# A change to a kernel

A Trainium2 kernel in raw Bass. Each change is traced through the code before it is run; then its result is given, and at the end why.

## The inputs

From the reference program:

~~~python
kernel_name = 'mk_gps_d2_gnn_r8_21a7ee'
~~~

The reference program's inputs, by name, type and shape:

~~~text
x: float32 [1250, 512]
src: int32 [20000]
dst: int32 [20000]
edge_attr_8: float32 [20000, 8]
L0_gnn_ln_g: float32 [512]
L0_gnn_ln_b: float32 [512]
L0_gnn_Wq: float32 [512, 512]
L0_gnn_bq: float32 [512]
L0_gnn_Wk: float32 [512, 512]
L0_gnn_bk: float32 [512]
L0_gnn_Wv: float32 [512, 512]
L0_gnn_bv: float32 [512]
L0_gnn_W1: float32 [512, 512]
L0_gnn_b1: float32 [512]
L0_gnn_W2: float32 [512, 512]
L0_gnn_b2: float32 [512]
L0_mix_Wqkv: float32 [1536, 512]
L0_mix_Wout: float32 [512, 512]
L0_mix_bout: float32 [512]
L0_ffn_Wg: float32 [512, 8]
L0_ffn_bg: float32 [8]
L0_ffn_W1: float32 [8, 512, 256]
L0_ffn_b1: float32 [8, 256]
L0_ffn_W2: float32 [8, 256, 512]
L0_ffn_b2: float32 [8, 512]
L1_gnn_W1l: float32 [512, 512]
L1_gnn_b1l: float32 [512]
L1_gnn_W1r: float32 [512, 512]
L1_gnn_W2l: float32 [512, 512]
L1_gnn_b2l: float32 [512]
L1_gnn_W2r: float32 [512, 512]
L1_gnn_ln1_w: float32 [512]
L1_gnn_ln1_b: float32 [512]
L1_gnn_ln2_w: float32 [512]
L1_gnn_ln2_b: float32 [512]
L1_mix_Wq: float32 [512, 512]
L1_mix_Wk: float32 [512, 512]
L1_mix_Wv: float32 [512, 512]
L1_mix_Wo: float32 [512, 512]
L1_mix_bo: float32 [512]
L1_mix_proj: float32 [266, 64]
L1_ffn_Wg: float32 [512, 16]
L1_ffn_bg: float32 [16]
L1_ffn_We: float32 [16, 512, 512]
L1_ffn_be: float32 [16, 512]
~~~

## The kernel

This version passes the check below. Parts that the changes do not touch are left out, as marked.

~~~python
from collections import namedtuple
from contextlib import ExitStack
import concourse.bass as bass
from concourse import mybir
import numpy as np
P = 128
N = 1250
D = 512
E = 20000
H = 8
HD = D // H
NT = 10
NP = NT * P
LAST = N - (NT - 1) * P
# ... lines 15 to 23 left out
M = 266
# ... lines 25 to 27 left out
SCALE = float(HD) ** -0.5
# ... lines 29 to 39 left out
def constants():
# ... lines 41 to 54 left out
    c[:, 648:650] = (i[:, None] // HD) == np.arange(2)[None, :]
    c[:, 656:784] = (i[:, None] // HD) == (i[None, :] // HD)
# ... lines 57 to 59 left out
class Build:
# ... lines 61 to 63 left out
    def over(self, name, new, shape, dt=F32, words=0):
        return self.nc.alloc_sbuf_tensor_at(f"s{self.stage}_{new}", shape, dt, offset=self.where[name] + 4 * words)
# ... lines 66 to 80 left out
    def semaphore(self, name):
        self.held.append(self.nc.alloc_semaphore(name))
# ... lines 83 to 90 left out
class Filler:
    def __init__(self, pe, banks, full, free):
        self.pe, self.banks, self.full, self.free, self.n = pe, banks, full, free, 0
    def take(self):
        n, k = self.n, len(self.banks)
        self.n += 1
        if n >= k:
            self.pe.wait_ge(self.free, n - k + 1)
        return self.banks[n % k]
    def done(self, ins):
        ins.then_inc(self.full, 1)
class Emptier:
    def __init__(self, eng, banks, full, free):
        self.eng, self.banks, self.full, self.free, self.n = eng, banks, full, free, 0
    def take(self):
        self.n += 1
        self.eng.wait_ge(self.full, self.n)
        return self.banks[(self.n - 1) % len(self.banks)]
    def done(self, ins):
        ins.then_inc(self.free, 1)
    def all_done(self):
        self.eng.wait_ge(self.free, self.n)
def product(nc, dst, lhs, rhs, first=True, last=True):
    for i, (x, y) in enumerate(zip(lhs, rhs)):
# ... lines 115 to 123 left out
    dst = fill.take()
    for t in range(nt):
        last = nc.tensor.transpose(dst[:, t * P:(t + 1) * P], rows[:, t0 + t, c * P:(c + 1) * P], ident)
    fill.done(last)
class Norm:
# ... lines 129 to 149 left out
    def apply(self, out, rows, t):
        return self.nc.scalar.activation(out[:, t, :], rows[:, t, :], ACT.Identity, scale=self.ln[:, 1, t:t + 1],
                                         bias=self.ln[:, 2, t:t + 1])
class RowNorm:
# ... lines 154 to 170 left out
    def apply(self, act, out, rows, n):
        act.wait_ge(self.ready_sem, n + 1)
        return self.nc.scalar.activation(out, rows, ACT.Identity, scale=self.ln[:, n % 4, 2:3], bias=self.ln[:, n % 4, 3:4])
# ... lines 174 to 177 left out
def prepare(b, top):
# ... lines 179 to 183 left out
    b.cols = psb("cols", [P, 28])
# ... lines 185 to 200 left out
    with ExitStack() as ctx:
# ... lines 202 to 211 left out
        pad = b.over("xn_rows", "pad", [P, ST // 4, RW])
# ... lines 213 to 217 left out
        lnb = b.over("hist", "lnb", [P, KC, P])
# ... lines 219 to 221 left out
        bias = sb("bias", [P, 2, D])
# ... lines 223 to 226 left out
        before = sb("before", [EP, EP], BF16)
        picks = [sb(f"pick{i}", [EP, 3, WB]) for i in range(2)]
        hilo = b.over("pick0", "hilo", [EP, 2, ET], I32)
# ... lines 230 to 233 left out
        bank = [ps(f"bank{i}", [P, D]) for i in range(8)]
# ... lines 235 to 246 left out
        def _(sp):
# ... lines 248 to 253 left out
            sp.dma_start(b.cols[:, :], a["c_cols"]).then_inc(s.gb_in, 16)
# ... lines 255 to 260 left out
            sp.dma_start(bias[:, 0, :], bcast(a[PROJ[0][1]])).then_inc(w_in[0], 16)
# ... lines 262 to 264 left out
            sp.dma_start(bias[:, 1, :], bcast(a[PROJ[1][1]])).then_inc(w_in[1], 16)
            for i in range(3):
                for j in range(NT):
                    n = i * NT + j
                    sp.wait_ge(s.kv_sb, n + 1)
                    if n == NT - 1:
                        sp.dma_start(w[0][:, :, :], row_chunks(a[PROJ[2][0]])).then_inc(w_in[2], 16)
                        sp.dma_start(bias[:, 0, :], bcast(a[PROJ[2][1]])).then_inc(w_in[2], 16)
# ... lines 273 to 295 left out
        def _(act):
            n = [0]
            def take():
                n[0] += 1
                act.wait_ge(s.tp, n[0])
                return bank[(n[0] - 1) % 4]
# ... lines 302 to 316 left out
            for t in range(NT):
                nc.scalar.activation(xn[:, t, :], b.R0[:, t, :], ACT.Identity, scale=ln[:, 1, t:t + 1],
                                     bias=ln[:, 2, t:t + 1]).then_inc(s.xn, 1)
            act.wait_ge(s.gb_in, 16)
            for t0, nt in GRP:
                for c in range(KC):
                    src = take()
                    cols = slice(t0 * P, (t0 + nt) * P)
                    nc.scalar.activation(xgT[:, c, cols], src[:, 0:nt * P], ACT.Copy, scale=b.cols[:, c:c + 1])
                    nc.scalar.activation(b.xnT[:, c, cols], src[:, 0:nt * P], ACT.Copy).then_inc(s.tp_free, 1)
        @block.vector
        def _(dve):
# ... lines 329 to 336 left out
            for part in range(4):
                t = slice(part * QT, (part + 1) * QT)
# ... lines 339 to 404 left out
            def project(i, t):
# ... lines 406 to 408 left out
                if t < 0:
                    dve.wait_ge(w_in[i], 32)
                    v.tensor_tensor(bias[:, i % 2, :], src[:, :], bias[:, i % 2, :], ALU.add).then_inc(s.mm_free, 1)
# ... lines 412 to 416 left out
                v.scalar_tensor_tensor(out=kvs[:, j % 4, :], in0=src[:, :], scalar=ln[:, 4, t:t + 1],
                                       in1=bias[:, i % 2, :], op0=ALU.mult, op1=ALU.add).then_inc(s.kv_sb, 1)
# ... lines 419 to 427 left out
            v.tensor_copy(lnb[:, :, :], b.cols[:, KC:2 * KC].unsqueeze(2).broadcast_to([P, KC, P])).then_inc(s.lnb, 1)
# ... lines 429 to 440 left out
            def take():
                n[0] += 1
                if n[0] > 4:
                    pe.wait_ge(s.tp_free, n[0] - 4)
                return bank[(n[0] - 1) % 4]
# ... lines 446 to 504 left out
def linear_attention(b, top):
    nc, a, cst = b.nc, b.a, b.cst
    ident = cst[:, 0:128]
    with ExitStack() as ctx:
        sb, ps, s = b.tools(ctx, "fa fa_free fd fd_free kmax kexp qsub qexp qn v_in krow qT_in ctx_in cv ca "
# ... lines 510 to 523 left out
        oh_hi = b.over("krow", "dst_hi", [P, ET * HB], BF16)
        oh_lo = b.over("krow", "dst_lo", [P, ET, LB], BF16, ET * HB // 2)
# ... lines 526 to 531 left out
        bank = [ps(f"bank{i}", [P, D]) for i in range(8)]
# ... lines 533 to 553 left out
        def _(pe):
# ... lines 555 to 614 left out
            for m in range(KC):
                pe.wait_ge(s.ctx_in, m + 1)
# ... lines 617 to 622 left out
        def _(act):
# ... lines 624 to 635 left out
            for m in range(KC):
                act.wait_ge(s.kmax, m + 1)
                nc.scalar.activation(kT[:, m, 0:N], kT[:, m, 0:N], ACT.Exp, bias=nmax[:, m:m + 1],
                                     accum_out=ksum[:, m:m + 1]).then_inc(s.kexp, 1)
            for t in range(NT):
                act.wait_ge(s.qsub, t + 1)
                nc.scalar.activation(q[:, t, :], q[:, t, :], ACT.Exp).then_inc(s.qexp, 1)
# ... lines 643 to 660 left out
        def _(dve):
# ... lines 662 to 674 left out
            each = lambda x: x.unsqueeze(2).broadcast_to([P, H, HD])
# ... lines 676 to 694 left out
            for m in range(KC):
                dve.wait_ge(s.fd, NT + m + 1)
                nc.vector.scalar_tensor_tensor(out=cx[:, m, :], in0=bank[4 + (NT + m) % 4][:, 0:P], scalar=rsum[:, m:m + 1],
                                               in1=cst[:, 656:784], op0=ALU.mult, op1=ALU.mult).then_inc(s.ctx_in, 1)
# ... lines 699 to 816 left out
def edge_softmax(b, top):
    nc, cst = b.nc, b.cst
    G = ST // 16
    with ExitStack() as ctx:
# ... lines 821 to 826 left out
        T = sb("T", [P, G, P])
# ... lines 828 to 835 left out
        bank = [ps(f"sb{i}", [P, D]) for i in range(8)]
# ... lines 837 to 917 left out
        def _(act):
# ... lines 919 to 924 left out
            nc.scalar.activation(W[:, :, :], W[:, :, :], ACT.Exp).then_inc(s.tpw, 1)
            act.wait_ge(s.tpw, 1)
def edge_sums(b, top):
    nc = b.nc
    with ExitStack() as ctx:
# ... lines 930 to 932 left out
        made, used, oh_s = (s.made0, s.made1), (s.used0, s.used1), (s.oh0, s.oh1)
# ... lines 934 to 962 left out
        def _(dve):
            link = chain(dve, s.cv)
            nc.vector.memset(zeros[:, :], 0.0).then_inc(s.zeroed, 1)
            def split(k):
                part = slice(k * PART, (k + 1) * PART)
# ... lines 968 to 973 left out
            for t in range(ST):
# ... lines 975 to 977 left out
                if u:
                    dve.wait_ge(used[i], u)
# ... lines 980 to 983 left out
                nc.vector.tensor_tensor(vw[i][:, :].rearrange("p (h d) -> p h d", h=H),
                                        vbuf[t % VB][:, :].rearrange("p (h d) -> p h d", h=H),
                                        W[:, t, :].unsqueeze(2).broadcast_to([P, H, HD]), ALU.mult).then_inc(made[i], 1)
        @block.tensor
        def _(pe):
            pe.wait_ge(s.zeroed, 1)
            at = bounds(b, pe)
            for j in range(NT):
# ... lines 992 to 997 left out
                with pe.Fori(at[j], at[j + 1]) as u:
                    for i in range(2):
# ... lines 1000 to 1007 left out
                        nc.tensor.matmul(V[:, :], ohf[i][:, :], vw[i][:, :], start=False, stop=False,
                                         skip_group_check=True).then_inc(used[i], 1)
# ... lines 1010 to 1028 left out
def attention_out(b, top):
    nc, a = b.nc, b.a
    ident = b.cst[:, 0:128]
    with ExitStack() as ctx:
# ... lines 1033 to 1035 left out
        bias = sb("bias", [P, 2, D])
        rden = sb("rden", [P, NT, H])
        norm = Norm(nc, sb, "x1")
        bank = [ps(f"bank{i}", [P, D]) for i in range(8)]
# ... lines 1040 to 1042 left out
        def _(sp):
# ... lines 1044 to 1046 left out
            sp.dma_start(bias[:, 0, :], bcast(a["L0_gnn_b2"])).then_inc(s.b_in, 16)
            sp.dma_start(bias[:, 1, :], bcast(a["L0_mix_bout"])).then_inc(s.b_in, 16)
        @block.gpsimd
        def _(pool):
            link = chain(pool, s.cp)
            pool.wait_ge(s.b_in, 32)
            link(nc.gpsimd.tensor_tensor(bias[:, 0, :], bias[:, 0, :], bias[:, 1, :], ALU.add))
            for t in range(NT):
                nc.gpsimd.tensor_tensor(R0[:, t, :], R0[:, t, :], bias[:, 0, :], ALU.add).then_inc(s.biased, 1)
        @block.vector
        def _(dve):
# ... lines 1058 to 1063 left out
            for t in range(NT):
                v.tensor_tensor(vals[:, t, :].rearrange("p (h d) -> p h d", h=H), vals[:, t, :].rearrange("p (h d) -> p h d", h=H),
                                rden[:, t, :].unsqueeze(2).broadcast_to([P, H, HD]), ALU.mult).then_inc(s.normed, 1)
            full = Emptier(dve, bank[4:], s.fd, s.fd_free)
# ... lines 1068 to 1075 left out
        def _(act):
            full = Emptier(act, bank[:4], s.fa, s.fa_free)
# ... lines 1078 to 1083 left out
            for m in range(KC):
                for c0, cw in CH:
                    src = full.take()
                    full.done(nc.scalar.activation(hT[:, m, c0:c0 + cw], src[:, 0:cw], ACT.Identity,
                                                   bias=b.cols[:, 8 + m:9 + m]))
# ... lines 1089 to 1100 left out
        def _(pe):
            fa = Filler(pe, bank[:4], s.fa, s.fa_free)
            fd = Filler(pe, bank[4:], s.fd, s.fd_free)
# ... lines 1104 to 1121 left out
def experts0(b, top):
    nc, a, cst = b.nc, b.a, b.cst
    ident = cst[:, 0:128]
    with ExitStack() as ctx:
# ... lines 1126 to 1142 left out
        bank = [ps(f"bank{i}", [P, D]) for i in range(8)]
        R0, xT = b.R0, b.xnT
        xh, xl = b.over("vals", "xh", [P, KC, NP], F32R), b.over("xnT", "xl", [P, KC, NP], F32R)
# ... lines 1146 to 1172 left out
        def _(pe):
            fa = Filler(pe, bank[:3], s.fa, s.fa_free)
            fd = Filler(pe, bank[3:], s.fd, s.fd_free)
# ... lines 1176 to 1191 left out
            for n, (e, i) in enumerate(ITEMS):
# ... lines 1193 to 1211 left out
        def _(act):
            full = Emptier(act, bank[:3], s.fa, s.fa_free)
# ... lines 1214 to 1216 left out
            nc.scalar.activation(pr[:, :, :], lg[:, :, :], ACT.Exp).then_inc(s.exp_s, 1)
# ... lines 1218 to 1224 left out
            for k in range(2 * len(ITEMS)):
# ... lines 1226 to 1230 left out
                full.done(nc.scalar.activation(g[k % 3][:, 0:cw], src[:, 0:cw], ACT.Gelu_apprx_tanh,
                                               bias=b.cols[:, 12 + 2 * e + k % 2:13 + 2 * e + k % 2]))
# ... lines 1233 to 1236 left out
        def _(dve):
            v = nc.vector
            link = chain(dve, s.cv)
            full = Emptier(dve, bank[3:], s.fd, s.fd_free)
            each = lambda x: x.unsqueeze(2).broadcast_to([P, NT, EXP0])
            col = lambda x: x.broadcast_to([P, NT, EXP0])
            for i, (c0, cw) in enumerate(CH):
# ... lines 1244 to 1277 left out
            for n, (e, i) in enumerate(ITEMS):
# ... lines 1279 to 1295 left out
def sage(b, top):
    nc, a, cst = b.nc, b.a, b.cst
    ident = cst[:, 0:128]
    with ExitStack() as ctx:
# ... lines 1300 to 1308 left out
        bank = [ps(f"bank{i}", [P, D]) for i in range(8)]
        R0, xn, xnT, AT = b.R0, b.vals, b.xnT, b.AT
        A32 = b.over("AT", "A32", [P, NT, NP])
# ... lines 1312 to 1329 left out
        def _(pe):
            fa = Filler(pe, bank[:2], s.fa, s.fa_free)
            fy = Filler(pe, bank[2:5], s.fy, s.fy_free)
            fd = Filler(pe, bank[5:], s.fd, s.fd_free)
# ... lines 1334 to 1363 left out
        def _(act):
            fa = Emptier(act, bank[:2], s.fa, s.fa_free)
            fy = Emptier(act, bank[2:5], s.fy, s.fy_half)
# ... lines 1367 to 1400 left out
        def _(dve):
            v = nc.vector
            link = chain(dve, s.cv)
            fy = Emptier(dve, bank[2:5], s.fy_half, s.fy_free)
            fd = Emptier(dve, bank[5:], s.fd, s.fd_free)
# ... lines 1406 to 1410 left out
                if t == 0:
                    dve.wait_ge(s.b_in, 16 * (layer + 1))
                src = fd.take()
                fd.done(v.tensor_tensor((h, xn)[layer][:, t, :], src[:, :], vec[:, 0, :], ALU.add))
                dve.wait_ge(s.fd_free, fd.n)
                dve.sem_inc(s.z_in, 1)
            for t in range(NT + 3):
                if t < NT:
                    norm.stats(dve, link, R0[:, t, :], t)
                if 1 <= t <= NT:
                    norm.scales(dve, link, t - 1)
                if t >= 3:
                    y_low_and_z(0, t - 3)
            for layer, out in ((0, h), (1, xn)):
                if layer:
                    for t in range(NT):
                        y_low_and_z(1, t)
                dve.wait_ge(s.lnv_in, 32 * (layer + 1))
                for t in range(NT + 3):
                    if t < NT:
                        src = fd.take()
                        fd.done(v.scalar_tensor_tensor(out=out[:, t, :], in0=src[:, :], scalar=rdeg[:, t:t + 1], in1=out[:, t, :],
                                                       op0=ALU.mult, op1=ALU.add))
                        fd.all_done()
                        norm.stats(dve, link, out[:, t, :], NT * (layer + 1) + t)
                    if 1 <= t <= NT:
                        norm.scales(dve, link, NT * (layer + 1) + t - 1)
                    if 2 <= t <= NT + 1:
                        dve.wait_ge(s.hn, layer * NT + t - 1)
                        v.tensor_tensor(out[:, t - 2, :], out[:, t - 2, :], vec[:, 1, :], ALU.mult).then_inc(s.hw, 1)
                    if t >= 3 and layer == 0:
                        dve.wait_ge(s.hb, t - 2)
                        v.scalar_tensor_tensor(out=h[:, t - 3, :], in0=h[:, t - 3, :], scalar=0.0, in1=xn[:, t - 3, :],
                                               op0=ALU.max, op1=ALU.add).then_inc(s.h1, 1)
        @block.gpsimd
        def _(pool):
            for layer, out in ((0, h), (1, xn)):
                pool.wait_ge(s.lnv_in, 32 * (layer + 1))
                for t in range(NT + 1):
                    if t < NT:
                        pool.wait_ge(s.hw, layer * NT + t + 1)
                        nc.gpsimd.tensor_tensor(out[:, t, :], out[:, t, :], vec[:, 2, :], ALU.add).then_inc(s.hb, 1)
                    if t:
                        u = t - 1
                        pool.wait_ge((s.h1, s.hb)[layer], layer * NT + u + 1)
                        if layer:
                            pool.wait_ge(s.mid, u + 1)
                        nc.gpsimd.tensor_tensor(R0[:, u, :], R0[:, u, :], out[:, u, :], ALU.add).then_inc((s.mid, s.x3a)[layer], 1)
def performer(b, top):
    nc, a, cst = b.nc, b.a, b.cst
    ident = cst[:, 0:128]
    EPS = 1e-4
    NORM = float(HD) ** -0.25
    VW = HD + 1
    with ExitStack() as ctx:
        sb, ps, s = b.tools(ctx, "xh xl w_in whs wls p_in p_zero ph pl v_in ones_in bo biased cv "
                                "fs fs_half fs_free fk fk_free sqs sq_used dg_free kin qin "
                                "km km_free gm gx gx_free kbias ek ek_free ekh ekl ctx_in ct ct_half ct_free kb_ps kb_in "
                                "dq dq_free kmx qbias rden scaled tq tq_half tq_free used oq_half oq_free fo fo_free o_in scr")
        T = [P, KC, NP]
        kh, kl = b.over("AT", "kh", T, F32R), b.over("AT", "kl", T, F32R, KC * NP)
        wst = b.over("AT", "wst", [P, KC, D], F32, 2 * KC * NP)
        xh, xl = b.over("vals", "xh", T, F32R), b.over("xnT", "xl", T, F32R)
        VN = NT * H * VW
        sb("v_reg", [P, max(2 * VN, 4 * 3 * D + 2 * 36 * HD)])
        vh, vl = (b.over("v_reg", n, [P, NT, H, VW], F32R, o) for n, o in (("vh", 0), ("vl", VN)))
        qp = [[b.over("v_reg", f"qp{i}{j}", [P, 3, D], F32R, (2 * i + j) * 3 * D) for j in range(2)]
              for i in range(2)]
        cx = [b.over("v_reg", f"cx{j}", [P, 36, HD], F32R, 12 * D + j * 36 * HD) for j in range(2)]
        heads_of = lambda x, cw, i: x[:cw, 12 * i:12 * i + 12, :].rearrange("p (q b) d -> p q b d", b=3)[:, :, 0:3:2, :]
        placed = lambda x, cw, i, h: x[:cw, 12 * i + 3 * (h // 2) + h % 2:12 * i + 3 * (h // 2) + h % 2 + 2, :].rearrange("p b d -> p (b d)")
        for n in ("E0", "E1"):
            sb(n, [P, H * M])
        cT, ks = sb("cT", [P, H, M]), sb("ks", [P, H, M])
        ef, eh, el = ([b.over(r, f"{n}{i}", [P, 4, M], dt, i * 4 * M) for i in range(2)]
                      for r, n, dt in (("E0", "ef", F32), ("E1", "eh", F32R), ("E0", "el", F32R)))
        WH, WL = ([b.over(r, f"{n}{i}", [P, KC, D], F32R) for i, r in enumerate(rs)]
                  for n, rs in (("WH", ("E0", "cT", "E0", "E1")), ("WL", ("E1", "ks", "E1", "cT"))))
        pj = sb("pj", [P, 2, M])
        ph, pl = sb("ph", [P, 2, M], F32R), sb("pl", [P, 2, M], F32R)
# ... lines 1491 to 1496 stand in the diff
        gr = sb("gr", [1, 4])
        ones = sb("ones", [P, P])
        scratch = sb("scratch", [P, M])
        bo = b.over("AT", "bo", [P, D], F32, 2 * KC * NP + KC * D)
        bank = [ps(f"bank{i}", [P, D]) for i in range(8)]
        R0 = b.R0
        valid = lambda t: P if t < NT - 1 else LAST
        GH = [(t0, nt, h) for t0, nt in GRP for h in range(H)]
        block = ctx.enter_context(nc.Block())
        @block.sync
        def _(sp):
            W = ("L1_mix_Wv", "L1_mix_Wk", "L1_mix_Wq", "L1_mix_Wo")
            sp.wait_ge(s.p_zero, 1)
            for i in range(2):
                sp.dma_start(pj[i * HD:(i + 1) * HD, i, :], a["L1_mix_projT"]).then_inc(s.p_in, 16)
            for i in range(4):
                if i:
                    sp.wait_ge(s.wls, i)
                sp.dma_start(wst[:, :, :], row_chunks(a[W[i]])).then_inc(s.w_in, 16)
                if i == 0:
                    sp.dma_start(bo[:, :], bcast(a["L1_mix_bo"])).then_inc(s.bo, 16)
        @block.gpsimd
        def _(pool):
            g = nc.gpsimd
            g.memset(pj[:, :, :], 0.0).then_inc(s.p_zero, 1)
            def split(i):
                pool.wait_ge(s.w_in, 16 * (i + 1))
                g.tensor_copy(WH[i][:, :, :], wst[:, :, :]).then_inc(s.whs, 1)
                pool.wait_ge(s.whs, i + 1)
                g.tensor_tensor(WL[i][:, :, :], wst[:, :, :], WH[i][:, :, :], ALU.subtract).then_inc(s.wls, 1)
            split(0)
            split(1)
            pool.wait_ge(s.p_in, 32)
            g.tensor_copy(ph[:, :, :], pj[:, :, :]).then_inc(s.ph, 1)
            pool.wait_ge(s.ph, 1)
            g.tensor_tensor(pl[:, :, :], pj[:, :, :], ph[:, :, :], ALU.subtract).then_inc(s.pl, 1)
            pool.wait_ge(s.bo, 16)
            for t in range(NT):
                g.tensor_tensor(R0[:, t, :], R0[:, t, :], bo[:, :], ALU.add).then_inc(s.biased, 1)
            pool.wait_ge(s.used, 2 * NT)
            split(2)
            for k, (t0, nt, h) in enumerate(GH):
                for t in range(nt):
                    if t == 0:
                        pool.wait_ge(s.rden, k + 1)
                    g.tensor_scalar(eq[k % 3][:, t, :], eq[k % 3][:, t, :], EPS, rd[:, t0 + t, h:h + 1], ALU.add,
                                    ALU.mult).then_inc(s.scaled, 1)
                if k == 2:
                    split(3)
# ... lines 1546 to 1551 stand in the diff
            dg = Filler(pe, bank[7:8], s.sq_used, s.dg_free)
            def transposed(i, x, nsq):
                pe.wait_ge(s.wls, i + 1)
                dst2 = dg.take()
                def squares(k):
                    m, (c0, cw) = k // len(CH), CH[k % len(CH)]
                    pe.wait_ge(s.sqs, nsq + k + 1)
                    for t in range(cw // P):
                        last = nc.tensor.matmul(dst2[:, (c0 // P + t) * H + 2 * m:(c0 // P + t) * H + 2 * m + 2],
                                                sq[k % 2][:, t * P:(t + 1) * P], cst[:, 648:650], start=True, stop=True)
                    last.then_inc(s.sq_used, 1)
                    return last
                for k in range(KC * len(CH)):
                    m, (c0, cw) = k // len(CH), CH[k % len(CH)]
                    dst = fs.take()
                    fs.done(product3(nc, dst[:, 0:cw], chunks(WH[i], m * P, P), chunks(WL[i], m * P, P),
                                     chunks(xh, c0, cw), chunks(xl, c0, cw)))
                    if k:
                        squares(k - 1)
                squares(KC * len(CH) - 1)
            pe.wait_ge(s.wls, 1)
            pe.wait_ge(s.xl, len(CH))
            for t in range(NT):
                dst = fs.take()
                fs.done(product3(nc, dst[:, :], tile(xh, t), tile(xl, t), chunks(WH[0]), chunks(WL[0])))
            transposed(1, None, 0)
# ... lines 1578 to 1588 stand in the diff
            pe.wait_ge(s.gm, 1)
            dst = gx.take()
            gx.done(nc.tensor.transpose(dst[0:1, 0:P], g1[:, 0:1], ident))
            pe.wait_ge(s.gm, 2)
            dst = gx.take()
            gx.done(nc.tensor.matmul(dst[:, 0:1], ones[0:1, :], gr[:, 0:1], start=True, stop=True))
            pe.wait_ge(s.km_free, km.n)
# ... lines 1596 to 1613 stand in the diff
                        last.then_inc(s.used, 1)
            pe.wait_ge(s.ctx_in, 8)
            pe.wait_ge(s.ek_free, ek.n)
            ct = Filler(pe, bank[0:3], s.ct, s.ct_free)
            for c0, cw in MC:
                dst = ct.take()
                for h in range(H):
                    last = nc.tensor.transpose(dst[:cw, h * HD:(h + 1) * HD], cT[:HD, h, c0:c0 + cw], ident[:HD, :HD])
                ct.done(last)
            kbf = Filler(pe, bank[4:7], s.kb_ps, s.kb_in)
            for h in range(H):
                dst = kbf.take()
                kbf.done(nc.tensor.matmul(dst[:, 0:M], ones[HD:VW, :], cT[HD:VW, h, :], start=True, stop=True))
            pe.wait_ge(s.ct_free, 3)
            dg.n = 0
            transposed(2, None, KC * len(CH))
            pe.wait_ge(s.qin, 1)
            pe.wait_ge(s.fs_free, fs.n)
            pe.wait_ge(s.kb_in, H)
            pe.wait_ge(s.dg_free, 2)
            dq = Filler(pe, bank[0:3], s.dq, s.dq_free)
            tq = Filler(pe, bank[3:6], s.tq, s.tq_free)
            oq = Filler(pe, bank[6:8], s.used, s.oq_free)
            nq = 0
            def dashes(k, tiles):
                if k < len(GH):
                    t0, nt, h = GH[k]
                    for t in tiles[:max(0, nt - tiles[0])]:
                        dst = dq.take()
                        dq.done(dash3(nc, dst[:, 0:M], t0 + t, h))
            for k in range(len(GH) + 3):
                dashes(k, (0, 1, 2))
                if k >= 3:
                    t0, nt, h = GH[k - 3]
                    pe.wait_ge(s.tq_free, 3 * (k - 2))
                    if h % 2 == 0:
                        pair = oq.take()
                    xs = qp[(k - 3) % 2]
                    ops = [(c, x, i, cw) for c, x in ((cx[0], xs[0]), (cx[1], xs[0]), (cx[0], xs[1])) for i, (_, cw) in enumerate(MC)]
                    for n, (c, x, i, cw) in enumerate(ops):
                        last = nc.tensor.matmul(pair[:, 0:nt * P], placed(c, cw, i, h), x[:cw, i, 0:nt * P], start=(h % 2 == 0 and n == 0),
                                                stop=(h % 2 == 1 and n == len(ops) - 1))
                    last.then_inc(s.used, 1)
                dashes(k, (3,))
                if 2 <= k < len(GH) + 2:
                    t0, nt, h = GH[k - 2]
                    nq += nt
                    pe.wait_ge(s.scaled, nq)
                    for c0, cw in MC:
                        dst = tq.take()
                        for t in range(nt):
                            last = nc.tensor.transpose(dst[:cw, t * P:(t + 1) * P], eq[(k - 2) % 3][:, t, c0:c0 + cw], ident)
                        tq.done(last)
            pe.wait_ge(s.oq_free, oq.n)
            pe.wait_ge(s.wls, 4)
            fo = Filler(pe, bank[0:6], s.fo, s.fo_free)
            for t in range(NT):
                dst = fo.take()
                fo.done(product3(nc, dst[:, :], tile(xh, t), tile(xl, t), chunks(WH[3]), chunks(WL[3])))
        @block.scalar
        def _(act):
            f = nc.scalar.activation
            for c0, cw in CH:
                f(xh[:, :, c0:c0 + cw], b.xnT[:, :, c0:c0 + cw], ACT.Copy).then_inc(s.xh, 1)
            fs = Emptier(act, bank[0:4], s.fs, s.fs_half)
            for t in range(NT):
                src = fs.take()
                fs.done(f(vh[:, t, :, 0:HD], src[:, :].rearrange("p (h d) -> p h d", h=H), ACT.Copy))
            def transposed(nsq):
                for k in range(KC * len(CH)):
                    m, (c0, cw) = k // len(CH), CH[k % len(CH)]
                    src = fs.take()
                    if nsq + k >= 2:
                        act.wait_ge(s.sq_used, nsq + k - 1)
                    f(sq[k % 2][:, 0:cw], src[:, 0:cw], ACT.Square, scale=NORM).then_inc(s.sqs, 1)
                    fs.done(f(kh[:, m, c0:c0 + cw], src[:, 0:cw], ACT.Copy, scale=NORM))
            transposed(0)
            act.wait_ge(s.kbias, 1)
            ek = Emptier(act, bank[0:4], s.ek, s.ek_free)
# ... lines 1693 to 1703 stand in the diff
            ct = Emptier(act, bank[0:3], s.ct, s.ct_half)
            for i, (_, cw) in enumerate(MC):
                src = ct.take()
                ct.done(f(heads_of(cx[0], cw, i), src[:cw, :].rearrange("p (q b d) -> p q b d", q=4, b=2), ACT.Copy))
            kbe = Emptier(act, bank[4:7], s.kb_ps, s.kb_in)
            for h in range(H):
                src = kbe.take()
                kbe.done(f(ks[:, h, :], src[:, 0:M], ACT.Copy))
            transposed(KC * len(CH))
            dq = Emptier(act, bank[0:3], s.dq, s.dq_free)
            tq = Emptier(act, bank[3:6], s.tq, s.tq_half)
            for k in range(len(GH) + 3):
                if k < len(GH):
                    t0, nt, h = GH[k]
                    if k >= 3:
                        act.wait_ge(s.tq, 3 * (k - 2))
                    for t in range(nt):
                        act.wait_ge(s.qbias, dq.n + 1)
                        src = dq.take()
                        dq.done(f(eq[k % 3][:, t, :], src[:, 0:M], ACT.Exp, bias=qb[:, t0 + t, h:h + 1]))
                if k >= 3:
                    t0, nt, h = GH[k - 3]
                    if h % 2:
                        act.wait_ge(s.used, 2 * NT + k - 2)
                        f(xh[:, h // 2, t0 * P:(t0 + nt) * P], bank[6 + ((k - 3) // 2) % 2][:, 0:nt * P], ACT.Copy).then_inc(s.oq_half, 1)
                if 2 <= k < len(GH) + 2:
                    t0, nt, h = GH[k - 2]
                    if k >= 4:
                        act.wait_ge(s.used, 2 * NT + k - 3)
                    for i, (_, cw) in enumerate(MC):
                        src = tq.take()
                        tq.done(f(qp[(k - 2) % 2][0][:cw, i, 0:nt * P], src[:cw, 0:nt * P], ACT.Copy))
        @block.vector
        def _(dve):
            v = nc.vector
            link = chain(dve, s.cv)
            v.memset(ones[:, :], 1.0)
            link(v.memset(kmax[:, :, :], -BIG))
            one = ones[:, 0:NT * H].rearrange("p (t h w) -> p t h w", t=NT, h=H)
            link(v.tensor_copy(vh[:, :, :, HD:VW], one))
            link(v.tensor_scalar(vl[:, :, :, HD:VW], one, 0.0, None, ALU.mult))
            dve.sem_inc(s.ones_in, 1)
            for i, (c0, cw) in enumerate(CH):
                dve.wait_ge(s.xh, i + 1)
                v.tensor_tensor(xl[:, :, c0:c0 + cw], b.xnT[:, :, c0:c0 + cw], xh[:, :, c0:c0 + cw], ALU.subtract).then_inc(s.xl, 1)
            fs = Emptier(dve, bank[0:4], s.fs_half, s.fs_free)
            for t in range(NT):
                src = fs.take()
                fs.done(v.tensor_tensor(vl[:, t, :, 0:HD], src[:, :].rearrange("p (h d) -> p h d", h=H), vh[:, t, :, 0:HD], ALU.subtract))
            def transposed(i, done):
                for k in range(KC * len(CH)):
                    m, (c0, cw) = k // len(CH), CH[k % len(CH)]
                    src = fs.take()
                    fs.done(v.scalar_tensor_tensor(out=kl[:, m, c0:c0 + cw], in0=src[:, 0:cw], scalar=NORM,
                                                   in1=kh[:, m, c0:c0 + cw], op0=ALU.mult, op1=ALU.subtract))
                dve.wait_ge(s.fs_free, fs.n)
                dve.sem_inc(done, 1)
                dve.wait_ge(s.sq_used, i * KC * len(CH))
                v.tensor_scalar(diag[:, i - 1, :, :], bank[7][:, 0:NT * H].rearrange("p (t h) -> p t h", t=NT), 0.5, None,
# ... lines 1763 to 1769 stand in the diff
                    km.done(v.tensor_reduce(kmax[:valid(t), t, h:h + 1], src[:valid(t), 0:M], AX.X, ALU.max))
            km.all_done()
            v.tensor_reduce(g1[:, 0:1], kmax[:, :, :], AX.XY, ALU.max).then_inc(s.gm, 1)
            gx = Emptier(dve, bank[7:8], s.gx, s.gx_free)
            src = gx.take()
            gx.done(v.tensor_reduce(gr[:, 0:1], src[0:1, 0:P], AX.X, ALU.max))
            gx.all_done()
            dve.sem_inc(s.gm, 1)
            src = gx.take()
            gx.done(v.tensor_copy(g1[:, 1:2], src[:, 0:1]))
            gx.all_done()
            v.tensor_scalar(kb[:, :, :], diag[:, 0, :, :], -1.0, g1[:, 1:2], ALU.mult, ALU.subtract).then_inc(s.kbias, 1)
# ... lines 1782 to 1790 stand in the diff
                src = ct.take()
                ct.done(v.tensor_tensor(heads_of(cx[1], cw, i), src[:cw, :].rearrange("p (q b d) -> p q b d", q=4, b=2),
                                        heads_of(cx[0], cw, i), ALU.subtract))
            for x in cx:
                link(v.tensor_scalar(x[:, 1:36:3, :], ones[:, 0:HD].unsqueeze(1).broadcast_to([P, 12, HD]), 0.0, None, ALU.mult))
            transposed(2, s.qin)
            dve.wait_ge(s.kb_in, H)
            tq = Emptier(dve, bank[3:6], s.tq_half, s.tq_free)
            oq = Emptier(dve, bank[6:8], s.oq_half, s.oq_free)
            n, before = 0, 0
            for k in range(len(GH) + 3):
                if 1 <= k <= len(GH):
                    t0, nt, h = GH[k - 1]
                    before += nt
                    dve.wait_ge(s.dq_free, before)
                    for t in range(nt):
                        if before - nt + t:
                            dve.wait_ge(s.scr, before - nt + t)
                        v.scalar_tensor_tensor(out=scratch[:, :], in0=eq[(k - 1) % 3][:, t, :], scalar=EPS, in1=ks[:, h, :],
                                               op0=ALU.add, op1=ALU.mult, accum_out=den[:, t0 + t, h:h + 1]).then_inc(s.scr, 1)
                    dve.wait_ge(s.scr, before)
                    v.reciprocal(rd[:, t0:t0 + nt, h:h + 1], den[:, t0:t0 + nt, h:h + 1]).then_inc(s.rden, 1)
                if k < len(GH):
                    t0, nt, h = GH[k]
                    for t in range(t0, t0 + nt):
                        n += 1
                        dve.wait_ge(s.dq, n)
                        v.tensor_reduce(qmax[:, t, h:h + 1], bank[(n - 1) % 3][:, 0:M], AX.X, ALU.max, negate=True).then_inc(s.kmx, 1)
                        dve.wait_ge(s.kmx, n)
                        v.tensor_tensor(qb[:, t, h:h + 1], qmax[:, t, h:h + 1], diag[:, 1, t, h:h + 1], ALU.subtract).then_inc(s.qbias, 1)
                if k >= 3:
                    t0, nt, h = GH[k - 3]
                    if h % 2:
                        src = oq.take()
                        cols = slice(t0 * P, (t0 + nt) * P)
                        oq.done(v.tensor_tensor(xl[:, h // 2, cols], src[:, 0:nt * P], xh[:, h // 2, cols], ALU.subtract))
                if 2 <= k < len(GH) + 2:
                    t0, nt, h = GH[k - 2]
                    for i, (_, cw) in enumerate(MC):
                        src = tq.take()
                        tq.done(v.tensor_tensor(qp[(k - 2) % 2][1][:cw, i, 0:nt * P], src[:cw, 0:nt * P],
                                                qp[(k - 2) % 2][0][:cw, i, 0:nt * P], ALU.subtract))
            fo = Emptier(dve, bank[0:6], s.fo, s.fo_free)
            for t in range(NT):
                dve.wait_ge(s.biased, t + 1)
                src = fo.take()
                fo.done(v.tensor_tensor(R0[:, t, :], R0[:, t, :], src[:, :], ALU.add))
            fo.all_done()
def expert1(b, top):
    nc, a, cst = b.nc, b.a, b.cst
    ident = cst[:, 0:128]
    with ExitStack() as ctx:
        sb, ps, s = b.tools(ctx, "fa fa_free fd fd_free g_in stats sd scaled xf xfT_in mean sc ex idx we_in be_in gate "
                                "y cv out_s")
        wg, bg = sb("wg", [P, KC, EXP1]), sb("bg", [1, EXP1])
        we, be = sb("we", [P, KC, D]), sb("be", [P, D])
        mean = sb("mean", [P, KC])
        sc = sb("sc", [1, 4, EXP1])
        mx8, ix8 = sb("mx8", [1, 8]), sb("ix8", [1, 8], U32)
        gate = sb("gate", [P, 1])
        ones = sb("ones", [1, P])
        y = sb("y", [P, NT, D])
        norm = Norm(nc, sb, "n")
        bank = [ps(f"bank{i}", [P, D]) for i in range(8)]
        R0, xfT, xf = b.R0, b.xnT, b.vals
        block = ctx.enter_context(nc.Block())
        @block.sync
        def _(sp):
            sp.dma_start(wg[:, :, :], row_chunks(a["L1_ffn_Wg"])).then_inc(s.g_in, 16)
            sp.dma_start(bg[:, :], bcast(a["L1_ffn_bg"], 1)).then_inc(s.g_in, 16)
            sp.wait_ge(s.idx, 1)
            e = sp.value_load(ix8[0:1, 0:1], min_val=0, max_val=EXP1 - 1)
            w = a["L1_ffn_We"].rearrange("e (c p) n -> p e c n", p=P)
            for c in range(KC):
                sp.dma_start(we[:, c, :], w[:, bass.ds(e, 1), c, :]).then_inc(s.we_in, 16)
            sp.dma_start(be[:, :], a["L1_ffn_be"][bass.ds(e, 1), :].broadcast_to([P, D])).then_inc(s.be_in, 16)
            for t in range(NT):
                sp.wait_ge(s.y, t + 1)
                rows = P if t < NT - 1 else LAST
                sp.dma_start(b.out[t * P:t * P + rows, :], y[:rows, t, :]).then_inc(s.out_s, 16)
            sp.wait_ge(s.out_s, 16 * NT)
        @block.tensor
        def _(pe):
            fa = Filler(pe, bank[:4], s.fa, s.fa_free)
            fd = Filler(pe, bank[4:], s.fd, s.fd_free)
# ... lines 1876 to 1891 left out
        def _(act):
            full = Emptier(act, bank[:4], s.fa, s.fa_free)
# ... lines 1894 to 1904 left out
            nc.scalar.activation(sc[:, 1, :], sc[:, 0, :], ACT.Exp).then_inc(s.ex, 1)
        @block.vector
        def _(dve):
            v = nc.vector
            link = chain(dve, s.cv)
            full = Emptier(dve, bank[4:], s.fd, s.fd_free)
# ... lines 1911 to 1970 left out
~~~

## The check

Each version is built for the chip and then run in the instruction-level simulator with its race detector on. The run must end, and the outputs must be finite and agree with the reference within bounds. A version can fail by a data race, a semaphore race, a deadlock, NaN or inf, wrong values, a read of memory that it has not written, or a refusal by the build. The simulator fills memory that was never written with NaN and refuses most reads of bytes that still belong to an earlier tile.

## Change 1, to the kernel above

~~~diff
--- before.py
+++ after.py
@@ -1491,6 +1491,7 @@
         sb("sq_reg", [P, 4 * M])
         sq = [b.over("sq_reg", f"sq{i}", [P, D], F32, i * D) for i in range(2)]
         eq = ef + [b.over("sq_reg", "ef2", [P, 4, M])]
+        el.append(b.over("sq_reg", "el2", [P, 4, M], F32R))
         diag = sb("diag", [P, 2, NT, H])
         kmax, kb, qmax, qb, den, rd = (sb(n, [P, NT, H]) for n in ("kmax", "kb", "qmax", "qb", "den", "rd"))
         g1 = sb("g1", [P, 4])
@@ -1546,6 +1547,13 @@
         def dash3(nc, dst, t, h):
             c, cols = h // 2, slice(t * P, (t + 1) * P)
             return product3(nc, dst, [kh[:, c, cols]], [kl[:, c, cols]], [ph[:, h % 2, :]], [pl[:, h % 2, :]])
+        def dash_pair(nc, dsts, t, h):
+            c, cols = h // 2, slice(t * P, (t + 1) * P)
+            for n, (x, y) in enumerate(((kh, ph), (kl, ph), (kh, pl))):
+                for i, dst in enumerate(dsts):
+                    half = slice(i * HD, (i + 1) * HD)
+                    last = nc.tensor.matmul(dst[:, 0:M], x[half, c, cols], y[half, i, :], start=(n == 0), stop=(n == 2))
+            return last
         @block.tensor
         def _(pe):
             fs = Filler(pe, bank[0:4], s.fs, s.fs_free)
@@ -1578,11 +1586,11 @@
             pe.wait_ge(s.pl, 1)
             pe.wait_ge(s.kin, 1)
             pe.wait_ge(s.fs_free, fs.n)
-            km = Filler(pe, bank[0:4], s.km, s.km_free)
-            for t in range(NT):
-                for h in range(H):
-                    dst = km.take()
-                    km.done(dash3(nc, dst[:, 0:M], t, h))
+            km = Filler(pe, bank[0:6], s.km, s.km_free)
+            for t in range(NT):
+                for h in range(0, H, 2):
+                    dsts = [km.take(), km.take()]
+                    dash_pair(nc, dsts, t, h).then_inc(s.km, 2)
             pe.wait_ge(s.ones_in, 1)
             gx = Filler(pe, bank[7:8], s.gx, s.gx_free)
             pe.wait_ge(s.dg_free, 1)
@@ -1596,18 +1604,18 @@
             pe.wait_ge(s.gx_free, 2)
             ek = Filler(pe, bank[0:4], s.ek, s.ek_free)
             for r in range(2):
-                if r:
-                    pe.wait_ge(s.ctx_in, 4)
-                for t in range(NT + 1):
+                for t in range(NT + 2):
                     if t < NT:
-                        for h in range(4):
-                            dst = ek.take()
-                            ek.done(dash3(nc, dst[:, 0:M], t, 4 * r + h))
-                    if t:
-                        u, n = t - 1, r * NT + t - 1
+                        for h in range(0, 4, 2):
+                            dsts = [ek.take(), ek.take()]
+                            dash_pair(nc, dsts, t, 4 * r + h).then_inc(s.ek, 2)
+                    if r and t == 2:
+                        pe.wait_ge(s.ctx_in, 4)
+                    if t >= 2:
+                        u, n = t - 2, r * NT + t - 2
                         pe.wait_ge(s.ekl, n + 1)
                         for h in range(4):
-                            for i, (x, y) in enumerate(((vh, eh[n % 2]), (vl, eh[n % 2]), (vh, el[n % 2]))):
+                            for i, (x, y) in enumerate(((vh, eh[n % 2]), (vl, eh[n % 2]), (vh, el[n % 3]))):
                                 last = nc.tensor.matmul(bank[4 + h][:VW, 0:M], x[:valid(u), u, 4 * r + h, :], y[:valid(u), h, :],
                                                         start=(u == 0 and i == 0), stop=(u == NT - 1 and i == 2),
                                                         skip_group_check=True)
@@ -1693,11 +1701,11 @@
             for r in range(2):
                 for t in range(NT):
                     n = r * NT + t
-                    if n >= 2:
-                        act.wait_ge(s.used, n - 1)
+                    if n >= 3:
+                        act.wait_ge(s.used, n - 2)
                     for h in range(4):
                         src = ek.take()
-                        ek.done(f(ef[n % 2][:valid(t), h, :], src[:valid(t), 0:M], ACT.Exp, bias=kb[:valid(t), t, 4 * r + h:4 * r + h + 1]))
+                        ek.done(f(eq[n % 3][:valid(t), h, :], src[:valid(t), 0:M], ACT.Exp, bias=kb[:valid(t), t, 4 * r + h:4 * r + h + 1]))
                 act.wait_ge(s.used, (r + 1) * NT)
                 for h in range(4):
                     f(cT[:VW, 4 * r + h, :], bank[4 + h][:VW, 0:M], ACT.Copy).then_inc(s.ctx_in, 1)
@@ -1763,7 +1771,7 @@
                                 ALU.mult).then_inc(s.dg_free, 1)
                 dve.wait_ge(s.dg_free, i)
             transposed(1, s.kin)
-            km = Emptier(dve, bank[0:4], s.km, s.km_free)
+            km = Emptier(dve, bank[0:6], s.km, s.km_free)
             for t in range(NT):
                 for h in range(H):
                     src = km.take()
@@ -1782,9 +1790,11 @@
             for n in range(2 * NT):
                 w = valid(n % NT)
                 dve.wait_ge(s.ek_free, 4 * n + 4)
-                v.tensor_scalar_add(eh[n % 2][:w, :, :], ef[n % 2][:w, :, :], EPS).then_inc(s.ekh, 1)
+                if n >= 2:
+                    dve.wait_ge(s.used, n - 1)
+                v.tensor_scalar_add(eh[n % 2][:w, :, :], eq[n % 3][:w, :, :], EPS).then_inc(s.ekh, 1)
                 dve.wait_ge(s.ekh, n + 1)
-                v.scalar_tensor_tensor(out=el[n % 2][:w, :, :], in0=ef[n % 2][:w, :, :], scalar=EPS,
+                v.scalar_tensor_tensor(out=el[n % 3][:w, :, :], in0=eq[n % 3][:w, :, :], scalar=EPS,
                                        in1=eh[n % 2][:w, :, :], op0=ALU.add, op1=ALU.subtract).then_inc(s.ekl, 1)
             ct = Emptier(dve, bank[0:3], s.ct_half, s.ct_free)
             for i, (_, cw) in enumerate(MC):
~~~

### Trace

**Step 1: the hunks.**
- Allocation: `el.append(b.over("sq_reg", "el2", [P, 4, M], F32R))`, a third low buffer on the bytes of `ef2`, `sq0` and `sq1`.
- `dash_pair`: six matmuls for two heads, K = 64 each, two PSUM banks.
- PE km: banks 0..5 instead of 0..3, `s.km` +2 per pair.
- PE ek: lag two instead of one, `s.ek` +2 per pair, the `s.ctx_in` wait moved to t == 2, `el[n % 3]`.
- ACT: `eq[n % 3]`, wait `s.used` >= n-2 from n = 3.
- DVE km: banks 0..5.
- DVE split: new wait `s.used` >= n-1 from n = 2, `eq[n % 3]`, `el[n % 3]`.

**Step 2: space and aliasing of `el2`.** `sq_reg` is `[P, 4 * M]`, 1064 words. `el2` needs 4 × 266 = 1064 words at offset 0, so it fits and adds no SBUF. `el` is a list from a comprehension, so `append` works, and `eq = ef + [...]` is a separate list of three. `el2` shares every byte with `eq[2]`. Does that destroy data? For n % 3 == 2 the DVE reads `eq[2]` into `eh`, then writes `el[2]` with `in0=eq[2]`, at identical addresses, element for element. `ef0`/`el0` and `ef1`/`el1` share E0 offsets in the same manner. Two SBUF inputs exclude the 2-port mode, and the overlap is exact, not shifted. The `el` write follows `dve.wait_ge(s.ekh, n + 1)`, so the first read has finished.

**Step 3: `sq` against the first `eq[2]` write.** ACT writes `eq[2]` at n = 2 with no `used` wait. Could PE still be reading `sq`? ACT stands behind `act.wait_ge(s.kbias, 1)`. DVE sets kbias after `transposed(1, s.kin)`, which contains `dve.wait_ge(s.sq_used, i * KC * len(CH))`, every square. On the other side, ACT reuses `sq` in the second `transposed` only after `act.wait_ge(s.used, (r + 1) * NT)` with r = 1, i.e. 20, when all reads of `el2` are over. Both ends are fenced.

**Step 4: arithmetic of `dash_pair`.** `pj` is zeroed and `pj[i * HD:(i + 1) * HD, i, :]` is filled, so `ph[:, h % 2, :]` is non-zero only on half h % 2. Contracting partitions 0..63 with `y[0:64, 0, :]` for even h, and 64..127 with `y[64:128, 1, :]` for odd h, drops only zero products. The three terms kh·ph, kl·ph, kh·pl match the `product3` operands. Both operands start at 0 or at 64, legal row positions; 266 columns fit one bank; both are F32R in SBUF.

**Step 5: row tiles and accumulation.** The Trainium skill's PSUM page warns that matmuls of different row tiles must not write one bank together, and that `first_mm` clears a whole bank. Do the pair's tiles share a bank? Takes come in twos, so over 4 or 6 banks row tile 0 always gets an even bank and row tile 1 an odd one. The two open groups lie in different banks, so neither start clears the other's bits. The context matmuls write banks 4..7, away from ek's 0..3.

**Step 6: increments by two.** `dash_pair(...).then_inc(s.km, 2)` hangs on the last matmul, n = 2, i = 1. The skill's TensorE page has MATMULs complete in program order, so the even bank is also complete. Emptier waits 1, 2, 3, 4 are met at 2, 2, 4, 4, all from PE. The overview's rule "compute semaphores by 1" raises the question whether 2 is refused. It is stated beside the DMA's 16; no printed line enforces or lifts it on a matmul. This stays a small build risk.

**Step 7: km in six banks.** There are 80 takes. Take index 6 waits `km_free` >= 1, index 79 waits >= 74. DVE reads bank (n-1) % 6 in the order t, h, the order of the pairs. Both takes precede either write. Banks 4 and 5 have no earlier writer in the printed lines of this stage: fs uses 0..3, dg uses 7. `pe.wait_ge(s.km_free, km.n)` is 80 and stands before ek and the context matmuls, so bank 4 is not overwritten under a DVE read.

**Step 8: ek progress, first trips.** PE t = 0 fills banks 0..3; t = 1 waits free 1..4; t = 2 waits free 5..8, i.e. ACT tile 1 done, then multiplies u = 0 behind ekl >= 1. ACT tiles 0, 1, 2 have no `used` wait. DVE tile 0 needs only `ek_free` 4. At t = 3 PE needs ACT tile 2, which is free to run. ACT tile 3 wants `used` >= 1, DVE tile 2 wants 1, both given by u = 0. DVE tile 3 wants 2, given by u = 1 at t = 3, which needs ekl 2 only. No cycle.

**Step 9: the turn between rounds.** In r = 0, t = 10 and 11 run u = 8 and 9 without takes; ACT tile 9 needed `used` >= 7. ACT then waits 10, reached at t = 11, and copies banks 4..7, giving `ctx_in` 4. PE in r = 1, t = 0 needs ACT tile 9 only; t = 1 needs tile 10, after the copies, which do not wait for PE any more. At t = 2 `pe.wait_ge(s.ctx_in, 4)` precedes u = 0 with its start in banks 4..7, so the moved wait still guards the overwrite. At the end, u = 9 (n = 19) needs ekl 20; DVE 19 needs `used` 18, from n = 17. Then ek.n = 80 and `ek_free` reaches 80.

**Step 10: buffer reuse.** ACT tile n overwrites tile n-3 in `eq[n % 3]`; `used` >= n-2 means tiles 0..n-3 are multiplied. For n = 12 that is 10, covering tile 9. DVE's reads of tile n-3 precede its ekl, hence `used`. DVE tile n overwrites `eh[n % 2]` of n-2; `used` >= n-1 covers tile n-2. Here the old ACT wait no longer protects `eh`, and the new DVE line does. PE indices n = r*NT + t - 2 equal DVE's n: at r = 1, u = 0, n = 10, `el[1]`, `eh[0]` on both sides. Rows: u = 9 uses 98 on all engines.

**Step 11: later users.** Pool's `split(2)` writes E0 and E1 after `used` >= 20, past the last read of `el` and `eh`. The tail still uses `dash3` and its own `dq` in banks 0..2 after the `fs_free` wait. Nothing unwritten is read.

**Step 12: weighing.** No fault was followed to a failure. The riskiest new access is the DVE write of `eh[n % 2]` with ACT one tile further ahead; `dve.wait_ge(s.used, n - 1)` closes it. The residue is a builder objection to +2 on a matmul or to the K = 64 F32R pairs. The forecast is a pass.

Verdict before the run: it passes the check (chance of passing: 87 in 100).

### Result

The version passed the check. It also gave the right result on a Trainium2 chip.

## Why change 1 passed

A near version failed with a data race:

~~~text
RaceCondition: Single-core race (core 0)
WRITE(s13_ef0_13501) without proper synchronization with prior op READ(s13_el0_13505) which is PE instruction #5145, but this WRITE is only synchronized with PE instructions through #5136.
Prior Instruction I-14384 :  PE Matmult out=[dt.float32@s13_bank4_set:[[512, 65], [1, 266]]] in=[dt.float32r@s13_el0_13505_set:[[1064, 128], [1, 266]], dt.float32r@s13_vh_13493_set:[[5200, 128], [1, 65]]] start_tensor_calc=False stop_tensor_calc=False tile_size=(128, 128) tile_position=(0, 0) 
[cut]
~~~

From that version to this one:

~~~diff
--- before.py
+++ after.py
@@ -1492,4 +1492,5 @@
         sq = [b.over("sq_reg", f"sq{i}", [P, D], F32, i * D) for i in range(2)]
         eq = ef + [b.over("sq_reg", "ef2", [P, 4, M])]
+        el.append(b.over("sq_reg", "el2", [P, 4, M], F32R))
         diag = sb("diag", [P, 2, NT, H])
         kmax, kb, qmax, qb, den, rd = (sb(n, [P, NT, H]) for n in ("kmax", "kb", "qmax", "qb", "den", "rd"))
@@ -1615,5 +1616,5 @@
                         pe.wait_ge(s.ekl, n + 1)
                         for h in range(4):
-                            for i, (x, y) in enumerate(((vh, eh[n % 2]), (vl, eh[n % 2]), (vh, el[n % 2]))):
+                            for i, (x, y) in enumerate(((vh, eh[n % 2]), (vl, eh[n % 2]), (vh, el[n % 3]))):
                                 last = nc.tensor.matmul(bank[4 + h][:VW, 0:M], x[:valid(u), u, 4 * r + h, :], y[:valid(u), h, :],
                                                         start=(u == 0 and i == 0), stop=(u == NT - 1 and i == 2),
@@ -1701,9 +1702,9 @@
                 for t in range(NT):
                     n = r * NT + t
-                    if n >= 2:
-                        act.wait_ge(s.ekl, n - 1)
+                    if n >= 3:
+                        act.wait_ge(s.used, n - 2)
                     for h in range(4):
                         src = ek.take()
-                        ek.done(f(ef[n % 2][:valid(t), h, :], src[:valid(t), 0:M], ACT.Exp, bias=kb[:valid(t), t, 4 * r + h:4 * r + h + 1]))
+                        ek.done(f(eq[n % 3][:valid(t), h, :], src[:valid(t), 0:M], ACT.Exp, bias=kb[:valid(t), t, 4 * r + h:4 * r + h + 1]))
                 act.wait_ge(s.used, (r + 1) * NT)
                 for h in range(4):
@@ -1792,7 +1793,7 @@
                 if n >= 2:
                     dve.wait_ge(s.used, n - 1)
-                v.tensor_scalar_add(eh[n % 2][:w, :, :], ef[n % 2][:w, :, :], EPS).then_inc(s.ekh, 1)
+                v.tensor_scalar_add(eh[n % 2][:w, :, :], eq[n % 3][:w, :, :], EPS).then_inc(s.ekh, 1)
                 dve.wait_ge(s.ekh, n + 1)
-                v.scalar_tensor_tensor(out=el[n % 2][:w, :, :], in0=ef[n % 2][:w, :, :], scalar=EPS,
+                v.scalar_tensor_tensor(out=el[n % 3][:w, :, :], in0=eq[n % 3][:w, :, :], scalar=EPS,
                                        in1=eh[n % 2][:w, :, :], op0=ALU.add, op1=ALU.subtract).then_inc(s.ekl, 1)
             ct = Emptier(dve, bank[0:3], s.ct_half, s.ct_free)
~~~

`ef{i}` and `el{i}` are the same words of E0, and `el2` the same words of `sq_reg` as `ef2`, so ACT's exponential for tile n destroys the low part of the tile that last used that slot. PE may still be multiplying it.

With three slots that tile is n-3. `act.wait_ge(s.used, n - 2)` lets ACT go on only after PE has finished tiles 0..n-3: tile 3 needs `used` 1. `eh` keeps two slots and DVE guards it with `dve.wait_ge(s.used, n - 1)`.

The near version kept two slots and had `act.wait_ge(s.ekl, n - 1)`. That count shows that DVE has written `el` of tile n-2, not that PE has read it. The message names a write of `ef0` not ordered with a PE read of `el0`, PE instruction #5145 against #5136. The writer is likely ACT's Exp, since it names no engine for the write; DVE only reads `ef`.

The rule comes from the code and the message: a slot shared by two names is free only after the last reader of either. Before the change, `act.wait_ge(s.used, n - 1)` over two slots provided it.

The trace in hindsight. The forecast was right. Step 10 decided it: `used` >= n-2 covers tile n-3 in the shared slot, and the DVE wait covers `eh`; step 2 had established the sharing. The pass settles step 6's doubt about `then_inc(s.km, 2)` and step 12's about the K = 64 F32R pairs, for the build and the simulator; the chip run gave the right result as well. Steps 5 and 7 stay reasoning from bank parity and `km_free` counts, with no failing run behind them.

To carry over. When a wait is loosened on a buffer whose bytes carry two names, check that the count awaited comes from the last reader of either name in that slot, and that other buffers the old wait covered have their own.
